# A change to a kernel

A Trainium2 kernel in Tile for eight cores. Each change is traced through the code before it is run; then its result is given, and at the end why.

## The inputs

From the reference program:

~~~python
kernel_name = 'mk_xattn_ffn_d1_seqx_r4_2a7713'
~~~

The reference program's inputs, by name, type and shape, before any split over the cores:

~~~text
x: bfloat16 [2, 1024, 256]
ctx_1024: bfloat16 [2, 64, 256]
L0_xattn_W1: bfloat16 [256, 256]
L0_xattn_b1: bfloat16 [256]
L0_xattn_W2: bfloat16 [256, 256]
L0_xattn_b2: bfloat16 [256]
L0_xattn_gamma: bfloat16 [256]
L0_xattn_beta: bfloat16 [256]
L0_ffn_Wr: bfloat16 [8, 256]
L0_ffn_W1: bfloat16 [8, 1024, 256]
L0_ffn_W2: bfloat16 [8, 256, 512]
~~~

## The kernel

This version passes the check below.

~~~python
from contextlib import ExitStack
from concourse import mybir
from concourse.libnrt import PhysicalAddress, logical_to_physical_core_id
from concourse.kernels.custom_comms.operand import get_peer_info
BF = mybir.dt.bfloat16
F32 = mybir.dt.float32
U32 = mybir.dt.uint32
ACT = mybir.ActivationFunctionType
ALU = mybir.AluOpType
ET = mybir.EngineType
GROUP = [list(range(8))]
NCH = 4
CAP = 128
LIMIT = CAP
def input_shard_spec():
    return {
        "x": (None, ("core_a", "core_b", "hbm"), None),
        "L0_ffn_W1": (("core_a", "core_b", "hbm"), None, None),
        "L0_ffn_W2": (("core_a", "core_b", "hbm"), None, None),
    }
def kernel(tc, ins, outs):
    nc = tc.nc
    V, S, G, T = nc.vector, nc.scalar, nc.gpsimd, nc.tensor
    out = outs[0]
    TT = range(2)
    with ExitStack() as es:
        pool = es.enter_context(tc.sbuf_pool(name="sb", bufs=1))
        wk = es.enter_context(tc.sbuf_pool(name="wk", bufs=2))
        hk = es.enter_context(tc.sbuf_pool(name="hk", bufs=4))
        pp = es.enter_context(tc.psum_pool(name="pp", bufs=8))
        es.enter_context(tc.manual_schedule(engines={ET.PE, ET.DVE, ET.Activation, ET.Pool, ET.SP}))
        def ps(shape, dt=F32):
            return pp.tile(shape, dt, name="ps")
        w1n = pool.tile([128, 8, 256], BF, name="w1n")
        w2n = pool.tile([128, 2, 512], BF, name="w2n")
        x_sb = pool.tile([128, 2, 256], BF, name="x_sb")
        ctx_sb = pool.tile([128, 256], BF, name="ctx_sb")
        w1x = pool.tile([128, 2, 256], BF, name="w1x")
        w2x = pool.tile([128, 2, 256], BF, name="w2x")
        rows = [pool.tile([1, 256], BF, name=f"row{i}") for i in range(4)]
        gb = [pool.tile([128, 256], BF, name=f"gb{i}") for i in range(2)]
        wr_sb = pool.tile([8, 256], BF, name="wr_sb")
        ld = nc.sync.dma_start
        ld(out=x_sb[:], in_=ins["x"].rearrange("t p c -> p t c"))
        nc.scalar.dma_start(out=ctx_sb[:], in_=ins["ctx_1024"].rearrange("b u c -> (b u) c"))
        ld(out=w1n[:], in_=ins["L0_ffn_W1"][0].rearrange("(t p) c -> p t c", p=128))
        ld(out=w2n[:], in_=ins["L0_ffn_W2"][0].rearrange("(t p) f -> p t f", p=128))
        for i, k in enumerate(("gamma", "beta", "b1")):
            ld(out=rows[i][:], in_=ins["L0_xattn_" + k][None, :])
        ld(out=w1x[:], in_=ins["L0_xattn_W1"].rearrange("(t p) c -> p t c", p=128))
        ld(out=rows[3][:], in_=ins["L0_xattn_b2"][None, :])
        ld(out=w2x[:], in_=ins["L0_xattn_W2"].rearrange("(t p) c -> p t c", p=128))
        ones_b = pool.tile([128, 128], BF, name="ones_b")
        V.memset(ones_b[:], 1.0)
        cst = pool.tile([128, 3], F32, name="cst")
        for i, v in enumerate((1.0, -0.5, 0.5)):
            V.memset(cst[:, i:i + 1], v)
        ones_f = pool.tile([128, 128], F32, name="ones_f")
        V.memset(ones_f[:], 1.0)
        warm = pool.tile([128, 1], F32, name="warm")
        S.activation(out=warm[:], in_=cst[:, 0:1], func=ACT.Exp)
        ident = pool.tile([128, 128], BF, name="ident")
        G.affine_select(out=ident[:], in_=ones_b[:], pattern=[[-1, 128]], compare_op=ALU.is_equal, fill=0.0, base=0, channel_multiplier=1)
        tri = pool.tile([128, 128], BF, name="tri")
        G.affine_select(out=tri[:], in_=ones_b[:], pattern=[[1, 128]], compare_op=ALU.is_gt, fill=0.0, base=0, channel_multiplier=-1)
        cum = [pool.tile([128, 128], BF, name=f"cum{t}") for t in TT]
        V.scalar_tensor_tensor(out=cum[0][:], in0=ident[:], scalar=-128.0, in1=tri[:], op0=ALU.mult, op1=ALU.add)
        V.scalar_tensor_tensor(out=cum[1][:], in0=ident[:], scalar=128.0, in1=tri[:], op0=ALU.mult, op1=ALU.subtract)
        G.dma_start(out=wr_sb[:], in_=ins["L0_ffn_Wr"][:, :])
        for i, k in enumerate(("gamma", "beta")):
            G.dma_start(out=gb[i][:], in_=ins["L0_xattn_" + k][None, :].broadcast_to([128, 256]))
        ident_f = pool.tile([128, 128], F32, name="ident_f")
        G.affine_select(out=ident_f[:], in_=ones_f[:], pattern=[[-1, 128]], compare_op=ALU.is_equal, fill=0.0, base=0, channel_multiplier=1)
        iota8 = pool.tile([128, 8], F32, name="iota8")
        G.iota(iota8[:], pattern=[[1, 8]], base=0, channel_multiplier=0, allow_small_or_imprecise_dtypes=True)
        iot = [pool.tile([128, 128], BF, name=f"iot{t}") for t in TT]
        G.iota(iot[0][:], pattern=[[1, 128]], base=-128, channel_multiplier=0, allow_small_or_imprecise_dtypes=True)
        G.iota(iot[1][:], pattern=[[1, 128]], base=1, channel_multiplier=0, allow_small_or_imprecise_dtypes=True)
        D = [dict() for _ in TT]
        def wt(t, key, shape, dt=F32):
            D[t][key] = wk.tile(shape, dt, name=key)
            return D[t][key]
        def bn(t, src, key):
            st = wt(t, key + "st", [128, 6])
            V.bn_stats(out=st[:], in_=src)
        def agg(t, key):
            mv = wt(t, key + "mv", [128, 2])
            V.bn_aggr(out=mv[:], in_=D[t][key + "st"][:])
        def rstd(t, eps, key, dt=F32, power=1):
            ve = wt(t, key + "ve", [128, 1])
            V.tensor_scalar(out=ve[:], in0=D[t][key + "mv"][:, 1:2], scalar1=eps, scalar2=None, op0=ALU.add)
            rs = wt(t, key + "rs", [128, 1], dt)
            G.tensor_tensor(out=rs[:], in0=ve[:], in1=cst[:, power:power + 1], op=ALU.pow)
        def aggr(t, eps, key, *k):
            agg(t, key)
            rstd(t, eps, key, *k)
        mine = [pool.tile([128, 768], BF, name=f"mine{j}") for j in range(NCH)]
        every = [pool.tile([128, 8, 768], BF, name=f"every{j}") for j in range(NCH)]
        own = {}
        cc_es = ExitStack()
        cc1 = cc_es.enter_context(tc.collective(replica_groups=GROUP, shared_outs=[e[:] for e in every], sems=NCH))
        def own_t(j, part):
            if part == 0:
                own[j] = ps([128, 768], BF)
                for ct in range(2):
                    for vg in range(2):
                        o = (ct * 2 + vg) * 128
                        T.transpose(own[j][:, o:o + 128], w1n[:, vg * 4 + j, ct * 128:(ct + 1) * 128], ident[:])
            else:
                for ct in range(2):
                    T.transpose(own[j][:, 512 + ct * 128:512 + (ct + 1) * 128], w2n[:, ct, j * 128:(j + 1) * 128], ident[:])
        def own_send(j):
            cc1.remote_dma_broadcast_einops(every[j][:], mine[j][:], remote_sem=cc1.sems[j], repeat="R p f -> S p R f")
        dm = ps([128, 128])
        def spin(n):
            for _ in range(n):
                T.matmul(dm[:], lhsT=ones_b[:], rhs=ones_b[:], start=True, stop=True)
        x1 = [pool.tile([128, 256], F32, name=f"x1_{t}") for t in TT]
        xb = [pool.tile([128, 256], F32, name=f"xb{t}") for t in TT]
        gbc = pool.tile([128, 2, 2], F32, name="gbc")
        bcol = pool.tile([128, 2], BF, name="bcol")
        b1r = pool.tile([128, 256], BF, name="b1r")
        b2r = pool.tile([128, 256], BF, name="b2r")
        srs = [pool.tile([128, 128], BF, name=f"sr{t}") for t in TT]
        pes = [pool.tile([128, 128], BF, name=f"pe{t}") for t in TT]
        for r in (*pes, b1r, b2r, *srs):
            V.memset(r[:], 0.0)
        gw = pool.tile([128, 2, 8], F32, name="gw")
        wh = pool.tile([128, 2, 2, 8], BF, name="wh")
        xg = [pool.tile([128, 2, 2, CAP], BF, name=f"xg{pr}") for pr in range(4)]
        def attn_y(t):
            d = D[t]
            y = wt(t, "y", [128, 256], BF)
            V.scalar_tensor_tensor(out=y[:], in0=d["va"][:], scalar=d["ri"][:], in1=d["q"][:], op0=ALU.mult, op1=ALU.add)
            p = d["yTp"] = ps([128, 2, 128], BF)
            for ct in range(2):
                T.transpose(p[:, ct, :], y[:, ct * 128:(ct + 1) * 128], ident[:])
            d["yT"] = [wk.tile([128, 128], BF, name=f"yT{ct}") for ct in range(2)]
        def yt(t):
            for ct in range(2):
                S.activation(out=D[t]["yT"][ct][:], in_=D[t]["yTp"][:, ct, :], func=ACT.Copy, scale=gbc[:, 0, ct:ct + 1])
        def attn_h(t):
            d = D[t]
            p = d["hp"] = ps([128, 2, 128])
            for dt in range(2):
                for ct in range(2):
                    T.matmul(p[:, dt, :], lhsT=w1x[:, ct, dt * 128:(dt + 1) * 128], rhs=d["yT"][ct][:], start=(ct == 0 and dt == 0), stop=False, skip_group_check=True)
        def std_row(t):
            d = D[t]
            p = ps([1, 128], BF)
            T.transpose(p[:], d["brs"][:], ident[:])
            d["sr"] = srs[t]
            V.tensor_copy(srs[t][0:1, :], p[:])
        def relu(t):
            d = D[t]
            for dt in range(2):
                T.matmul(d["hp"][:, dt, :], lhsT=b1r[:, dt * 128:(dt + 1) * 128], rhs=d["sr"][:], start=False, stop=True, skip_group_check=True)
            hid = wt(t, "hid", [128, 2, 128], BF)
            S.activation(out=hid[:], in_=d["hp"][:], func=ACT.Relu)
        def z_a(t):
            d = D[t]
            z = d["z"] = ps([128, 256])
            T.matmul(z[:], lhsT=d["sr"][:], rhs=b2r[:], start=True, stop=False)
            for ct in range(2):
                T.matmul(z[:, ct * 128:(ct + 1) * 128], lhsT=d["yT"][ct][:], rhs=ident[:], start=False, stop=False, skip_group_check=True)
        def z_b(t):
            d = D[t]
            for dt in range(2):
                T.matmul(d["z"][:], lhsT=d["hid"][:, dt, :], rhs=w2x[:, dt, :], start=False, stop=(dt == 1))
        def zt_a(t):
            d = D[t]
            zt = d["zT"] = ps([128, 2, 128])
            for ct in range(2):
                T.matmul(zt[:, ct, :], lhsT=b2r[:, ct * 128:(ct + 1) * 128], rhs=d["sr"][:], start=(ct == 0), stop=False, skip_group_check=True)
                T.matmul(zt[:, ct, :], lhsT=ident[:], rhs=d["yT"][ct][:], start=False, stop=False, skip_group_check=True)
        def zt_b(t):
            d = D[t]
            for ct in range(2):
                for dt in range(2):
                    T.matmul(d["zT"][:, ct, :], lhsT=w2x[:, dt, ct * 128:(ct + 1) * 128], rhs=d["hid"][:, dt, :], start=False, stop=(dt == 1), skip_group_check=True)
            zs = wt(t, "zs", [128, 2, 128])
            S.copy(zs[:], d["zT"][:])
        def ve2(t):
            v = wt(t, "ve2", [128, 1])
            V.tensor_scalar(out=v[:], in0=D[t]["bve"][:], scalar1=1e-6, scalar2=None, op0=ALU.mult)
        def stats_z(t):
            d = D[t]
            bn(t, d["z"][:], "c")
            aggr(t, d["ve2"][:], "c")
        def xlogit(t):
            d = D[t]
            p = ps([128, 8])
            n = 0
            for src in (d["xT"], bcol):
                for i in range(2):
                    for ct in range(2):
                        l = src[:, ct, :] if src is not bcol else bcol[:, ct:ct + 1].broadcast_to([128, 128])
                        T.matmul(p[:], lhsT=l, rhs=wh[:, i, ct, :], start=(n == 0), stop=(n == 7))
                        n += 1
            xl = wt(t, "xl", [128, 8])
            S.copy(xl[:], p[:])
        def zlogit(t):
            d = D[t]
            p = d["lgp"] = ps([128, 8])
            for ct in range(2):
                T.matmul(p[:], lhsT=d["zs"][:, ct, :], rhs=gw[:, ct, :], start=(ct == 0), stop=(ct == 1))
        def x1_a(t):
            a = wt(t, "a", [128, 256])
            V.scalar_tensor_tensor(out=a[:], in0=D[t]["z"][:], scalar=D[t]["cmv"][:, 0:1], in1=gb[0][:], op0=ALU.subtract, op1=ALU.mult)
        def x1_b(t):
            d = D[t]
            V.scalar_tensor_tensor(out=x1[t][:], in0=d["a"][:], scalar=d["crs"][:], in1=xb[t][:], op0=ALU.mult, op1=ALU.add)
        def stats_x1(t):
            d = D[t]
            bn(t, x1[t][:], "d")
            aggr(t, 1e-5, "d")
        def norm(t):
            d = D[t]
            nm = wt(t, "nm", [128, 1])
            V.tensor_scalar(out=nm[:], in0=d["dmv"][:, 0:1], scalar1=d["drs"][:], scalar2=-1.0, op0=ALU.mult, op1=ALU.mult)
            xn = wt(t, "xn", [128, 256], BF)
            S.activation(out=xn[:], in_=x1[t][:], func=ACT.Identity, scale=d["drs"][:], bias=nm[:])
        def route(t):
            d = D[t]
            lg = wt(t, "lg", [128, 8])
            V.scalar_tensor_tensor(out=lg[:], in0=d["lgp"][:], scalar=d["crs"][:], in1=d["xl"][:], op0=ALU.mult, op1=ALU.add)
            yield
            m8 = wt(t, "m8", [128, 8])
            V.max(out=m8[:], in_=lg[:])
            yield
            mk = wt(t, "mk", [128, 9], BF)
            V.tensor_scalar(out=mk[:, 0:8], in0=lg[:], scalar1=m8[:, 1:2], scalar2=None, op0=ALU.is_ge)
            p = ps([128, 8])
            T.matmul(p[:], lhsT=cum[t][:], rhs=mk[:, 0:8], start=True, stop=True)
            yield
            pb = wt(t, "pb", [128, 8])
            V.tensor_copy(pb[:], p[:])
            d["sh"] = [wk.tile([128, 2, CAP], BF, name=f"sh{pr}") for pr in range(4)]
            yield
        def onehot(t, e, eng=V):
            eng.tensor_scalar(out=D[t]["sh"][e // 2][:, e % 2, :], in0=iot[t][:], scalar1=D[t]["pb"][:, e:e + 1], scalar2=None, op0=ALU.is_equal)
        def gather(pr):
            p = ps([128, 2, 2, CAP])
            e = pr * 2
            for ct in range(2):
                for t in TT:
                    T.matmul(p[:, ct, :, :], lhsT=D[t]["xn"][:, ct * 128:(ct + 1) * 128], rhs=D[t]["sh"][pr][:], start=(t == 0 and ct == 0), stop=(t == 1), skip_group_check=True)
            S.copy(xg[pr][:], p[:])
        xp = []
        spin(18)
        for t in TT:
            p = ps([128, 2, 128], BF)
            xp.append(p)
            for ct in range(2):
                T.transpose(p[:, ct, :], x_sb[:, t, ct * 128:(ct + 1) * 128], ident[:])
            wt(t, "xT", [128, 2, 128], BF)
        spin(6)
        ks = pool.tile([128, 1], F32, name="ks")
        kj = pool.tile([128, 256], BF, name="kj")
        S.activation(out=kj[:], in_=ctx_sb[:], func=ACT.Copy, scale=1.0 / 256, accum_out=ks[:])
        S.copy(D[0]["xT"][:], xp[0][:])
        S.copy(D[1]["xT"][:], xp[1][:])
        bn(0, x_sb[:, 0, :], "a")
        bn(1, x_sb[:, 1, :], "a")
        aggr(0, 1e-5, "a")
        kc = pool.tile([128, 256], BF, name="kc")
        V.tensor_scalar(out=kc[:], in0=ctx_sb[:], scalar1=ks[:], scalar2=None, op0=ALU.subtract)
        kp = ps([128, 2, 128], BF)
        for ct in range(2):
            T.transpose(kp[:, ct, :], kc[:, ct * 128:(ct + 1) * 128], ident[:])
        spin(4)
        aggr(1, 1e-5, "a")
        kct = pool.tile([128, 2, 128], BF, name="kct")
        V.tensor_scalar(out=kct[:], in0=kp[:], scalar1=1.0 / 16, scalar2=None, op0=ALU.mult)
        ws = [pool.tile([8, 1], F32, name=f"ws{i}") for i in range(2)]
        wj = pool.tile([8, 256], BF, name="wj")
        wc = [pool.tile([8, 256], F32, name=f"wc{i}") for i in range(2)]
        wg = pool.tile([8, 256], F32, name="wg")
        S.activation(out=wj[:], in_=wr_sb[:], func=ACT.Copy, scale=1.0 / 256, accum_out=ws[0][:])
        G.tensor_scalar(out=wc[0][:], in0=wr_sb[:], scalar1=ws[0][:], scalar2=None, op0=ALU.subtract)
        G.tensor_tensor(out=wg[:], in0=wc[0][:], in1=gb[0][0:8, :], op=ALU.mult)
        for t in TT:
            p = D[t]["sc"] = ps([128, 64])
            for ct in range(2):
                T.matmul(p[:], lhsT=D[t]["xT"][:, ct, :], rhs=kct[:, ct, t * 64:(t + 1) * 64], start=(ct == 0), stop=(ct == 1))
        own_t(0, 0)
        spin(8)
        own_t(0, 1)
        for t in TT:
            mx = wt(t, "mx", [128, 1])
            V.reduce_max(mx[:], D[t]["sc"][:], axis=mybir.AxisListType.X)
        for t in TT:
            d = D[t]
            nb = wt(t, "nb", [128, 1])
            V.tensor_scalar(out=nb[:], in0=d["mx"][:], scalar1=d["ars"][:], scalar2=-1.0, op0=ALU.mult, op1=ALU.mult)
            pe = pes[t]
            sm = wt(t, "sm", [128, 1])
            S.activation(out=pe[:, t * 64:(t + 1) * 64], in_=d["sc"][:], func=ACT.Exp, bias=nb[:], scale=d["ars"][:], accum_out=sm[:])
            wt(t, "pT", [128, 128], BF)
            d["pTp"] = ps([128, 128], BF)
            T.transpose(d["pTp"][:], pe[:], ident[:])
            d["va"] = ps([128, 256])
        def qn(t):
            q = wt(t, "q", [128, 256])
            V.tensor_scalar(out=q[:], in0=x_sb[:, t, :], scalar1=D[t]["amv"][:, 0:1], scalar2=D[t]["ars"][:], op0=ALU.subtract, op1=ALU.mult)
        qn(0)
        qn(1)
        for t in TT:
            ri = wt(t, "ri", [128, 1])
            V.reciprocal(ri[:], D[t]["sm"][:])
            V.tensor_copy(D[t]["pT"][:], D[t]["pTp"][:])
        S.copy(mine[0][:], own[0][:])
        for t in TT:
            T.matmul(D[t]["va"][:], lhsT=D[t]["pT"][:], rhs=kc[:], start=True, stop=True)
        gp = ps([128, 2, 2])
        for i in range(2):
            for ct in range(2):
                T.matmul(gp[:, i, ct:ct + 1], lhsT=rows[i][:, ct * 128:(ct + 1) * 128], rhs=ones_b[0:1, 0:1], start=True, stop=True)
        G.tensor_tensor(out=xb[0][:], in0=x_sb[:, 0, :], in1=gb[1][:], op=ALU.add)
        own_send(0)
        S.activation(out=wj[:], in_=wg[:], func=ACT.Copy, scale=1.0 / 256, accum_out=ws[1][:])
        attn_y(0)
        V.tensor_copy(gbc[:], gp[:])
        V.tensor_copy(bcol[:], gp[:, 1, :])
        own_t(1, 0)
        attn_y(1)
        bn(0, D[0]["y"][:], "b")
        bn(1, D[1]["y"][:], "b")
        agg(0, "b")
        agg(1, "b")
        G.tensor_tensor(out=b2r[0:1, :], in0=rows[1][:], in1=rows[3][:], op=ALU.add)
        G.tensor_scalar(out=wc[1][:], in0=wg[:], scalar1=ws[1][:], scalar2=None, op0=ALU.subtract)
        rstd(0, 1e-6, "b", BF, 2)
        rstd(1, 1e-6, "b", BF, 2)
        yt(0)
        yt(1)
        own_t(1, 1)
        S.copy(mine[1][:], own[1][:])
        p = ps([1, 256])
        T.matmul(p[:], lhsT=ones_b[0:1, 0:1], rhs=rows[2][:], start=True, stop=False)
        for ct in range(2):
            T.matmul(p[:], lhsT=bcol[:, ct:ct + 1], rhs=w1x[:, ct, :], start=False, stop=(ct == 1))
        attn_h(0)
        S.copy(b1r[0:1, :], p[:])
        attn_h(1)
        spin(2)
        std_row(0)
        p = ps([128, 2, 2, 8])
        for i in range(2):
            for ct in range(2):
                T.transpose(p[:, i, ct, :], wc[i][:, ct * 128:(ct + 1) * 128], ident_f[0:8, 0:8])
        std_row(1)
        G.tensor_tensor(out=xb[1][:], in0=x_sb[:, 1, :], in1=gb[1][:], op=ALU.add)
        own_send(1)
        relu(0)
        z_a(0)
        relu(1)
        V.tensor_copy(gw[:], p[:, 1, :, :])
        V.tensor_copy(wh[:, 0, :, :], p[:, 0, :, :])
        V.tensor_tensor(out=wh[:, 1, :, :], in0=p[:, 0, :, :], in1=wh[:, 0, :, :], op=ALU.subtract)
        z_a(1)
        z_b(0)
        zt_a(0)
        z_b(1)
        ve2(0)
        ve2(1)
        stats_z(0)
        x1_a(0)
        stats_z(1)
        zt_b(0)
        zt_a(1)
        zt_b(1)
        xlogit(0)
        xlogit(1)
        own_t(2, 0)
        zlogit(0)
        own_t(2, 1)
        zlogit(1)
        S.activation(out=warm[:], in_=cst[:, 0:1], func=ACT.Silu)
        S.copy(mine[2][:], own[2][:])
        own_t(3, 0)
        own_t(3, 1)
        S.copy(mine[3][:], own[3][:])
        spin(10)
        r0, r1 = route(0), route(1)
        x1_b(0)
        next(r0)
        x1_a(1)
        next(r0)
        bn(0, x1[0][:], "d")
        next(r0)
        x1_b(1)
        agg(0, "d")
        next(r1)
        bn(1, x1[1][:], "d")
        rstd(0, 1e-5, "d")
        next(r1)
        agg(1, "d")
        spin(6)
        next(r0)
        rstd(1, 1e-5, "d")
        own_send(2)
        next(r1)
        spin(10)
        onehot(0, 0)
        onehot(0, 1)
        norm(0)
        next(r1)
        onehot(1, 0)
        onehot(1, 1)
        xn = wt(1, "xn", [128, 256], BF)
        V.tensor_scalar(out=xn[:], in0=x1[1][:], scalar1=D[1]["dmv"][:, 0:1], scalar2=D[1]["drs"][:], op0=ALU.subtract, op1=ALU.mult)
        own_send(3)
        for t in TT:
            for e in (6, 7):
                onehot(t, e, G)
        for e in (2, 4):
            for t in TT:
                for i in range(2):
                    onehot(t, e + i)
        for j in range(NCH):
            cc1.wait_inc(cc1.sems[j], 16, acquire=[every[j][:]])
        cc_es.close()
        gs = pool.tile([128, 8], F32, name="gs")
        shT = [pool.tile([128, 2, 2, 128], BF, name=f"shT{pr}") for pr in range(4)]
        wms = []
        def gates():
            for t in TT:
                d = D[t]
                dl = wt(t, "dl", [128, 1])
                V.tensor_tensor(out=dl[:], in0=d["m8"][:, 1:2], in1=d["m8"][:, 0:1], op=ALU.subtract)
                V.tensor_scalar(out=dl[:], in0=dl[:], scalar1=d["drs"][:], scalar2=0.5, op0=ALU.mult, op1=ALU.mult)
            yield
            for t in TT:
                th = wt(t, "th", [128, 1])
                S.activation(out=th[:], in_=D[t]["dl"][:], func=ACT.Tanh)
            yield
            for t in TT:
                d = D[t]
                w1 = wt(t, "w1", [128, 1])
                V.tensor_scalar(out=w1[:], in0=d["th"][:], scalar1=0.5, scalar2=0.5, op0=ALU.mult, op1=ALU.add)
                k0 = wt(t, "k0", [128, 8])
                V.tensor_scalar(out=k0[:], in0=d["lg"][:], scalar1=d["m8"][:, 0:1], scalar2=d["th"][:], op0=ALU.is_ge, op1=ALU.mult)
            yield
            for t in TT:
                d = D[t]
                wm = wt(t, "wm", [128, 8], BF)
                V.tensor_scalar(out=d["mk"][:, 8:9], in0=d["m8"][:, 2:3], scalar1=d["m8"][:, 1:2], scalar2=256.0, op0=ALU.is_ge, op1=ALU.mult)
                V.scalar_tensor_tensor(out=wm[:], in0=d["mk"][:, 0:8], scalar=d["w1"][:], in1=d["k0"][:], op0=ALU.mult, op1=ALU.subtract)
            yield
            p = ps([128, 9])
            for t in TT:
                T.matmul(p[:], lhsT=ones_b[:], rhs=D[t]["mk"][:], start=(t == 0), stop=(t == 1))
            V.reduce_max(most[:], p[:], axis=mybir.AxisListType.X)
            V.tensor_copy(most_i[:], most[0:1, :])
            yield
            slot_gates()
            yield
            over.append(nc.values_load(most_i[:], engines=[ET.PE, ET.DVE, ET.Activation], min_val=0, max_val=65536))
            yield
        most = pool.tile([128, 1], F32, name="most")
        most_i = pool.tile([1, 1], mybir.dt.int32, name="most_i")
        over = []
        def dense():
            xT = pool.tile([128, 2, 256], BF, name="xnT")
            wd = [pool.tile([128, 8], F32, name=f"wd{t}") for t in TT]
            for t in TT:
                V.memset(acc[t][:], 0.0)
            for t in TT:
                d = D[t]
                p = ps([128, 2, 128], BF)
                for ct in range(2):
                    T.transpose(p[:, ct, :], d["xn"][:, ct * 128:(ct + 1) * 128], ident[:])
                V.tensor_copy(xT[:, :, t * 128:(t + 1) * 128], p[:])
                i8 = pool.tile([128, 8], U32, name=f"i8{t}")
                V.max_index(out=i8[:], in_max=d["m8"][:], in_values=d["lg"][:])
                i8f = pool.tile([128, 2], F32, name=f"i8f{t}")
                V.tensor_copy(i8f[:], i8[:, 0:2])
                w0 = pool.tile([128, 1], F32, name=f"w0{t}")
                V.tensor_scalar(out=w0[:], in0=d["th"][:], scalar1=-0.5, scalar2=0.5, op0=ALU.mult, op1=ALU.add)
                wa = pool.tile([128, 8], F32, name=f"wa{t}")
                V.tensor_scalar(out=wa[:], in0=iota8[:], scalar1=i8f[:, 0:1], scalar2=w0[:], op0=ALU.is_equal, op1=ALU.mult)
                V.tensor_scalar(out=wd[t][:], in0=iota8[:], scalar1=i8f[:, 1:2], scalar2=d["w1"][:], op0=ALU.is_equal, op1=ALU.mult)
                V.tensor_tensor(out=wd[t][:], in0=wd[t][:], in1=wa[:], op=ALU.add)
            hs = {}
            def up(e, j):
                h = ps([128, 2, 256])
                for vg in (1, 0):
                    for ct in range(2):
                        o = (ct * 2 + vg) * 128
                        T.matmul(h[:, vg, :], lhsT=every[j][:, e, o:o + 128], rhs=xT[:, ct, :], start=(ct == 0), stop=(ct == 1))
                sg = hk.tile([128, 256], BF, name="sgd")
                S.activation(out=sg[:], in_=h[:, 1, :], func=ACT.Silu)
                hs[e, j] = hk.tile([128, 256], BF, name="acd")
                V.tensor_tensor(out=hs[e, j][:], in0=h[:, 0, :], in1=sg[:], op=ALU.mult)
            def down(e, j):
                if j == 0:
                    hs[e] = ps([128, 2, 256])
                for t in TT:
                    T.matmul(hs[e][:, t, :], lhsT=hs[e, j][:, t * 128:(t + 1) * 128], rhs=every[j][:, e, 512:768], start=(j == 0 and t == 0), stop=(j == NCH - 1), skip_group_check=True)
                if j == NCH - 1:
                    for t in TT:
                        V.scalar_tensor_tensor(out=x1[t][:], in0=hs[e][:, t, :], scalar=wd[t][:, e:e + 1], in1=x1[t][:], op0=ALU.mult, op1=ALU.add)
            ej = [(e, j) for e in range(8) for j in range(NCH)]
            for k in range(len(ej) + 2):
                if k < len(ej):
                    up(*ej[k])
                if k >= 2:
                    down(*ej[k - 2])
        def slot_gates():
            p = ps([128, 8])
            for e in range(8):
                for t in TT:
                    T.matmul(p[:, e:e + 1], lhsT=D[t]["sh"][e // 2][:, e % 2, :], rhs=D[t]["wm"][:, e:e + 1], start=(t == 0), stop=(t == 1))
            V.tensor_copy(gs[:], p[:])
        def slot_transpose(pr):
            p = ps([128, 2, 2, 128], BF)
            for t in TT:
                for i in range(2):
                    T.transpose(p[:, t, i, :], D[t]["sh"][pr][:, i, :], ident[:])
            V.tensor_copy(shT[pr][:], p[:])
        yb = [ps([128, 2, 256]) for _ in range(3)]
        yp = [yb[e // 2][:, e % 2, :] for e in range(6)] + [ps([128, 256])[:] for _ in range(2)]
        steps = [(j, pr) for j in range(NCH) for pr in range(4)]
        acts = {}
        def first(k):
            j, pr = steps[k]
            ev = every[j]
            h = ps([128, 2, 2, CAP])
            for vg in (1, 0):
                for i in range(2):
                    for ct in range(2):
                        o = (ct * 2 + vg) * 128
                        T.matmul(h[:, vg, i, :], lhsT=ev[:, pr * 2 + i, o:o + 128], rhs=xg[pr][:, ct, i, :], start=(ct == 0), stop=(ct == 1))
            sg = hk.tile([128, 2, CAP], BF, name="sg")
            S.activation(out=sg[:], in_=h[:, 1, :, :], func=ACT.Silu)
            ac = acts[k] = hk.tile([128, 2, CAP], BF, name="ac")
            V.tensor_tensor(out=ac[:], in0=h[:, 0, :, :], in1=sg[:], op=ALU.mult)
        def second(k):
            j, pr = steps[k]
            for i in range(2):
                T.matmul(yp[pr * 2 + i], lhsT=acts[k][:, i, :], rhs=every[j][:, pr * 2 + i, 512:768], start=(j == 0 and (i == 0 or pr == 3)), stop=(j == NCH - 1), skip_group_check=True)
        acc = None
        ys = [pool.tile([128, 256], BF, name=f"ys{e}") for e in range(8)]
        def combine(pr):
            es2 = (2 * pr, 2 * pr + 1)
            for e in es2:
                if pr == 2 or e == 7:
                    V.tensor_scalar(out=ys[e][:], in0=yp[e], scalar1=gs[:, e:e + 1], scalar2=None, op0=ALU.mult)
                else:
                    S.activation(out=ys[e][:], in_=yp[e], func=ACT.Copy, scale=gs[:, e:e + 1])
        def scatter(pr, t):
            for e in (2 * pr, 2 * pr + 1):
                T.matmul(acc[t][:], lhsT=shT[pr][:, t, e % 2, :], rhs=ys[e][:], start=(e == 0), stop=(e == 7), skip_group_check=True)
        n = len(steps)
        g = gates()
        slot_transpose(0)
        gather(0)
        gather(1)
        slot_transpose(1)
        for k in range(n + 2):
            if k < n:
                first(k)
            if k < 2:
                gather(k + 2)
            if k >= 2:
                second(k - 2)
            if k > 1:
                next(g, None)
            if k in (9, 10):
                slot_transpose(k - 7)
            if k == n:
                acc = [ps([128, 256]) for _ in TT]
            if k >= n - 2:
                combine(k - (n - 2))
                if k == n:
                    scatter(0, 0)
        for pr in range(1, 4):
            scatter(pr, 0)
        for pr in range(4):
            scatter(pr, 1)
        with tc.If(over[0] > LIMIT, preferred_fallthrough_block=False):
            dense()
        o_sb = [pool.tile([128, 256], BF, name=f"o{t}") for t in TT]
        o_in = [pool.tile([128, 8, 256], BF, name=f"oin{t}") for t in TT]
        ov = out.rearrange("t (r p) c -> p t r c", p=128)
        def at(arm, r):
            k = logical_to_physical_core_id(arm.logical - arm.logical % 8 + r, arm.node_id_4, trn_type="TRN2")
            return PhysicalAddress.from_phys(k, node_id=arm.node_id_4)
        def total(t):
            V.tensor_tensor(out=o_sb[t][:], in0=acc[t][:], in1=x1[t][:], op=ALU.add)
        with tc.collective(replica_groups=GROUP, shared_outs=[o[:] for o in o_in], sems=2) as cc:
            for arm in tc.SwitchCoreId([ET.Pool, ET.SP, ET.DVE], n=256):
                r = arm.logical % 8
                to = get_peer_info(arm.pa, at(arm, 0))
                n_in = sum(get_peer_info(at(arm, q), at(arm, 0)).peer_dma_mask.bit_count() for q in range(1, 8))
                if not r:
                    cc.wait_entry_barrier(synchronizes=[o[:] for o in o_in])
                for t in TT:
                    total(t)
                    if r:
                        cc.remote_dma(o_in[t][:, r, :], o_sb[t][:], remote_sem=cc.sems[t], pid=to.peer_pid, routing_id=to.peer_routing_id, dma_engine_mask=to.peer_dma_mask)
                    else:
                        nc.sync.dma_start(out=ov[:, t, 0, :], in_=o_sb[t][:])
                if not r:
                    for t in TT:
                        cc.wait_inc(cc.sems[t], n_in, acquire=[o_in[t][:]])
                        nc.sync.dma_start(out=ov[:, t, 1:8, :], in_=o_in[t][:, 1:8, :])
~~~

## The check

Each version is built for the chip and then run in the instruction-level simulator with its race detector on. The run must end, and the outputs must be finite and agree with the reference within bounds. A version can fail by a data race, a semaphore race, a deadlock, NaN or inf, wrong values, a read of memory that it has not written, or a refusal by the build. The simulator fills memory that was never written with NaN and refuses most reads of bytes that still belong to an earlier tile. Tile gives a tile its slot at its first write; tiles of one tag take their slots in the order in which the code first writes them, while other ready work may be reordered; a deadlock over slots is found when the kernel is built.

## Change 1, to the kernel above

~~~diff
--- before.py
+++ after.py
@@ -11,7 +11,7 @@
 GROUP = [list(range(8))]
 NCH = 4
 CAP = 128
-LIMIT = CAP
+LIMIT = 4
 def input_shard_spec():
     return {
         "x": (None, ("core_a", "core_b", "hbm"), None),
@@ -270,8 +270,9 @@
             T.transpose(kp[:, ct, :], kc[:, ct * 128:(ct + 1) * 128], ident[:])
         spin(4)
         aggr(1, 1e-5, "a")
-        kct = pool.tile([128, 2, 128], BF, name="kct")
-        V.tensor_scalar(out=kct[:], in0=kp[:], scalar1=1.0 / 16, scalar2=None, op0=ALU.mult)
+        kct = [pool.tile([128, 2, 64], BF, name=f"kct{t}") for t in TT]
+        for t in TT:
+            V.tensor_scalar(out=kct[t][:], in0=kp[:, :, t * 64:(t + 1) * 64], scalar1=1.0 / 16, scalar2=None, op0=ALU.mult)
         ws = [pool.tile([8, 1], F32, name=f"ws{i}") for i in range(2)]
         wj = pool.tile([8, 256], BF, name="wj")
         wc = [pool.tile([8, 256], F32, name=f"wc{i}") for i in range(2)]
@@ -282,7 +283,7 @@
         for t in TT:
             p = D[t]["sc"] = ps([128, 64])
             for ct in range(2):
-                T.matmul(p[:], lhsT=D[t]["xT"][:, ct, :], rhs=kct[:, ct, t * 64:(t + 1) * 64], start=(ct == 0), stop=(ct == 1))
+                T.matmul(p[:], lhsT=D[t]["xT"][:, ct, :], rhs=kct[t][:, ct, :], start=(ct == 0), stop=(ct == 1))
         own_t(0, 0)
         spin(8)
         own_t(0, 1)
@@ -451,21 +452,24 @@
             p = ps([128, 9])
             for t in TT:
                 T.matmul(p[:], lhsT=ones_b[:], rhs=D[t]["mk"][:], start=(t == 0), stop=(t == 1))
-            V.reduce_max(most[:], p[:], axis=mybir.AxisListType.X)
-            V.tensor_copy(most_i[:], most[0:1, :])
+            V.tensor_scalar(out=cnt[:, 0:8], in0=p[:, 0:8], scalar1=p[:, 8:9], scalar2=None, op0=ALU.add)
+            V.reduce_max(cnt[:, 8:9], cnt[:, 0:8], axis=mybir.AxisListType.X)
+            V.tensor_copy(cnt_i[:], cnt[0:1, :])
+            V.tensor_scalar(out=fits[:], in0=cnt[:, 0:8], scalar1=float(LIMIT), scalar2=None, op0=ALU.is_le)
             yield
             slot_gates()
             yield
-            over.append(nc.values_load(most_i[:], engines=[ET.PE, ET.DVE, ET.Activation], min_val=0, max_val=65536))
-            yield
-        most = pool.tile([128, 1], F32, name="most")
-        most_i = pool.tile([1, 1], mybir.dt.int32, name="most_i")
+            over.append(tokens(8))
+            yield
+        cnt = pool.tile([128, 9], F32, name="cnt")
+        cnt_i = pool.tile([1, 9], mybir.dt.int32, name="cnt_i")
+        fits = pool.tile([128, 8], F32, name="fits")
         over = []
+        def tokens(e):
+            return nc.values_load(cnt_i[0:1, e:e + 1], engines=[ET.PE, ET.DVE, ET.Activation], min_val=0, max_val=131072)
         def dense():
             xT = pool.tile([128, 2, 256], BF, name="xnT")
             wd = [pool.tile([128, 8], F32, name=f"wd{t}") for t in TT]
-            for t in TT:
-                V.memset(acc[t][:], 0.0)
             for t in TT:
                 d = D[t]
                 p = ps([128, 2, 128], BF)
@@ -482,37 +486,35 @@
                 V.tensor_scalar(out=wa[:], in0=iota8[:], scalar1=i8f[:, 0:1], scalar2=w0[:], op0=ALU.is_equal, op1=ALU.mult)
                 V.tensor_scalar(out=wd[t][:], in0=iota8[:], scalar1=i8f[:, 1:2], scalar2=d["w1"][:], op0=ALU.is_equal, op1=ALU.mult)
                 V.tensor_tensor(out=wd[t][:], in0=wd[t][:], in1=wa[:], op=ALU.add)
-            hs = {}
             def up(e, j):
-                h = ps([128, 2, 256])
+                h = hd[j % 3]
                 for vg in (1, 0):
                     for ct in range(2):
                         o = (ct * 2 + vg) * 128
                         T.matmul(h[:, vg, :], lhsT=every[j][:, e, o:o + 128], rhs=xT[:, ct, :], start=(ct == 0), stop=(ct == 1))
-                sg = hk.tile([128, 256], BF, name="sgd")
+                sg = sgd[j]
                 S.activation(out=sg[:], in_=h[:, 1, :], func=ACT.Silu)
-                hs[e, j] = hk.tile([128, 256], BF, name="acd")
-                V.tensor_tensor(out=hs[e, j][:], in0=h[:, 0, :], in1=sg[:], op=ALU.mult)
+                V.tensor_tensor(out=acd[j][:], in0=h[:, 0, :], in1=sg[:], op=ALU.mult)
             def down(e, j):
-                if j == 0:
-                    hs[e] = ps([128, 2, 256])
                 for t in TT:
-                    T.matmul(hs[e][:, t, :], lhsT=hs[e, j][:, t * 128:(t + 1) * 128], rhs=every[j][:, e, 512:768], start=(j == 0 and t == 0), stop=(j == NCH - 1), skip_group_check=True)
+                    T.matmul(yd[:, t, :], lhsT=acd[j][:, t * 128:(t + 1) * 128], rhs=every[j][:, e, 512:768], start=(j == 0 and t == 0), stop=(j == NCH - 1), skip_group_check=True)
                 if j == NCH - 1:
                     for t in TT:
-                        V.scalar_tensor_tensor(out=x1[t][:], in0=hs[e][:, t, :], scalar=wd[t][:, e:e + 1], in1=x1[t][:], op0=ALU.mult, op1=ALU.add)
-            ej = [(e, j) for e in range(8) for j in range(NCH)]
-            for k in range(len(ej) + 2):
-                if k < len(ej):
-                    up(*ej[k])
-                if k >= 2:
-                    down(*ej[k - 2])
+                        V.scalar_tensor_tensor(out=x1[t][:], in0=yd[:, t, :], scalar=wd[t][:, e:e + 1], in1=x1[t][:], op0=ALU.mult, op1=ALU.add)
+            for e in range(8):
+                ne = tokens(e)
+                with tc.If(ne > LIMIT, preferred_fallthrough_block=False):
+                    for j in range(NCH + 2):
+                        if j < NCH:
+                            up(e, j)
+                        if j >= 2:
+                            down(e, j - 2)
         def slot_gates():
             p = ps([128, 8])
             for e in range(8):
                 for t in TT:
                     T.matmul(p[:, e:e + 1], lhsT=D[t]["sh"][e // 2][:, e % 2, :], rhs=D[t]["wm"][:, e:e + 1], start=(t == 0), stop=(t == 1))
-            V.tensor_copy(gs[:], p[:])
+            V.tensor_tensor(out=gs[:], in0=p[:], in1=fits[:], op=ALU.mult)
         def slot_transpose(pr):
             p = ps([128, 2, 2, 128], BF)
             for t in TT:
@@ -579,6 +581,10 @@
             scatter(pr, 0)
         for pr in range(4):
             scatter(pr, 1)
+        hd = [ps([128, 2, 256]) for _ in range(3)]
+        yd = ps([128, 2, 256])
+        sgd = [pool.tile([128, 256], BF, name=f"sgd{j}") for j in range(NCH)]
+        acd = [pool.tile([128, 256], BF, name=f"acd{j}") for j in range(NCH)]
         with tc.If(over[0] > LIMIT, preferred_fallthrough_block=False):
             dense()
         o_sb = [pool.tile([128, 256], BF, name=f"o{t}") for t in TT]
~~~

### Trace

1. The hunks, in order.
   - `LIMIT` goes from 128 to 4. `CAP` stays 128, so slot shapes do not move.
   - `kct` splits into two bf16 tiles [128, 2, 64], each written from half of the columns of `kp`.
   - The score matmul reads `kct[t][:, ct, :]`.
   - `gates` writes `cnt` [128, 9], `cnt_i` [1, 9] and `fits` [128, 8] instead of `most` and `most_i`. `over` comes from `tokens(8)`, with a `max_val` of 131072.
   - `dense` loses the memset of `acc`. `up`/`down` use `hd`, `yd`, `sgd` and `acd`, and each expert gets a load and a nested `tc.If`.
   - `slot_gates` multiplies by `fits`.
   - `hd` (3 banks), `yd` (1 bank), `sgd` and `acd` (4 tiles each) are created before the outer `If`.

2. `kct`. `kp[:, :, t * 64:(t + 1) * 64]` has shape [128, 2, 64], equal to `kct[t][:]`. For t=0 it covers columns 0..63 of both halves, for t=1 columns 64..127. The old rhs was `kct[:, ct, t * 64:(t + 1) * 64]`, the same elements. PSUM is only read here, in bf16, and the write goes to SBUF. Both writes precede both matmuls. The values are unchanged.

3. Counts. `p` is the ones matmul over `mk`: columns 0..7 hold tokens per expert, column 8 holds 256 times the number of tokens whose second and third logits tie. `mk[:, 8:9]` is written one generator step earlier. `V.tensor_scalar(out=cnt[:, 0:8], in0=p[:, 0:8], scalar1=p[:, 8:9], ...)` has a PSUM tensor and a PSUM scalar. Is that two PSUM inputs on VectorE? The Trainium skill's PSUM page limits an instruction to one PSUM tensor input and says that pointer scalars do not count. The operand is legal.

4. `V.reduce_max(cnt[:, 8:9], cnt[:, 0:8], ...)` reads columns 0..7 and writes column 8, with no overlap. `cnt_i` then copies all nine columns of partition 0, all written by that point. The largest possible value is 256 + 65536 = 65792, below 131072. The old bound of 65536 would have been short of this sum, so the raised constant fits. The VectorE chain is same-engine read after write, which needs a semaphore; Tile derives it from the tile accesses.

5. Are `cnt`, `cnt_i`, `fits` and `tokens` bound in time? `gates` is a generator; `g = gates()` comes after all four definitions. The first `next(g, None)` is at k=2. Bodies run at k=2 (`dl`), 3 (`th`), 4 (`w1`, `k0`), 5 (`wm`, `mk`), 6 (counts, `fits`), 7 (`slot_gates`), 8 (`tokens(8)`). `fits` is written at k=6 and read at k=7. `over[0]` exists long before the `If`, and `gs` is first used by `combine` at k=14.

6. Does the split between slot path and dense path count each expert exactly once? `fits` is `cnt <= 4`; the inner branch is `ne > LIMIT`, hence `cnt > 4`, on the same number. An expert with 64 tokens has `gs` = 0, so `ys` = 0 times a finite `yp`, and dense adds it into `x1`. An expert with 3 tokens keeps its gates and its inner block is skipped. The outer test uses the maximum, so it is taken whenever any inner one is. With a tie every count is at least 256, `fits` is all zero and every expert goes dense.

7. Removed memset. `acc` now holds scatter sums: dense experts contribute 0, fitting ones their share. `total` adds `acc` and `x1`, so keeping `acc` is required, not harmful. Could 0 times `yp` be NaN? With more than 128 tokens slots collide in the one-hots, but `xg` is then a finite sum of rows. No infinity source is visible.

8. Inner loop, expert 0, j from 0 to 5: up 0 (`hd[0]`), up 1 (`hd[1]`), up 2 (`hd[2]`) then down 0, up 3 (`hd[0]` again) then down 1, then down 2, down 3. Up 3 overwrites `hd[0]`, read by ScalarE in `Silu` and VectorE in the multiply of up 0. Both are issued earlier and wait only on up 0's matmuls, so no cycle forms. `acd[j]` is next written by the following expert, after down j has read it; that write-after-read is a tracked tile dependency.

9. `yd` accumulation. `start` is true only at j=0, t=0; it clears the bits of the whole bank. The t=1 half then overwrites at j=0 and adds at j=1..3. Both halves lie in one 2 KiB bank, 2 x 256 fp32, so this is the idiom with one clearing matmul. VectorE reads both after j=3. The next expert's start writes `yd` only behind those reads. In `hd`, group vg=1 is finished before vg=0 clears the bits, and data stays.

10. PSUM slots. Live after the scatters: `acc`, 2 banks. In dense: two transposes `p`, then `hd[0]`, `hd[1]`, `hd[2]`, `yd` in that first-write order. 2 + 2 + 4 = 8, even if neither `p` were freed, against `bufs=8`. The `yp` banks end their use in `combine`, before the `If`. No later `ps` tile exists, so `yd` living until expert 7 blocks nobody.

11. First write inside a branch. `hd`, `yd`, `sgd` and `acd` are first written in expert 0's block and used in blocks 1..7. If block 0 is skipped at run time, does any later block read stale bytes? Each block writes `hd`, `sgd`, `acd` and starts `yd` before reading. Whether slot waits placed in a skipped block still hold for the next depends on builder handling that is not printed. With 512 assignments over 8 experts, about 64 each on average, a skipped block needs 4 or fewer tokens, which is unlikely.

12. `tokens(e)` inside the outer branch loads on PE, DVE and Activation, the engines whose `over` register decided it; no Pool or SP work sits in `dense`. `cnt_i` is never rewritten. Register use for eight loads is not visible; a refusal there would be a guess.

13. Dense values: `i8` gives the two indices, `w0` = 0.5 - 0.5·th and `w1` = 0.5 + 0.5·th, with th negative for the second logit, so the weights match the softmax pair. `xnT` covers both token tiles. `wd` multiplies fp32 `yd` into `x1`. The path now runs for real, and its arithmetic holds.

14. Space: `sgd` and `acd` are 8 x 512 B, equal to the old four-slot pairs. The count tiles add tens of bytes. It closes.

15. Weighing. No certain fault was met. The riskiest new access is the use of `hd` and `yd` across sibling nested branches with a first write in block 0; it is closed for the values by each block's own `start` writes, and the slot total of step 10 fits. The open remainder is builder handling of nested branches and registers. The forecast is a pass.

Verdict before the run: it passes the check (chance of passing: 75 in 100).

### Result

The version passed the check.

## Why change 1 passed

A near version deadlocked:

~~~text
concourse.bass_interp.DeadlockException: Deadlock detected!
Tile ps_1023 (needed by I-1019, BassTileConditionalBlock from kernel.py::588) is waiting for a slot of tag 'ps' (without tag= or offset=, a tile's tag is its name) of pool 'pp' (bufs=8); only 2 of that tag's slots are held (by ps_995, ps_996), but this control-flow block can't start until as many are free as its body uses.
If the tiles on a line above must be live at the same time, raise bufs= for their tag or give some of them another tag.
Core 0, ins I-1537, BassTileSwitchBlock from kernel.py::599 deadlocked waiting for instruction I-1229, InstTensorScalarPtr from kernel.py::507 to complete in instruction I-1537
[cut]
~~~

From that version to this one:

~~~diff
--- before.py
+++ after.py
@@ -487,23 +487,19 @@
                 V.tensor_scalar(out=wd[t][:], in0=iota8[:], scalar1=i8f[:, 1:2], scalar2=d["w1"][:], op0=ALU.is_equal, op1=ALU.mult)
                 V.tensor_tensor(out=wd[t][:], in0=wd[t][:], in1=wa[:], op=ALU.add)
-            hs = {}
             def up(e, j):
-                h = ps([128, 2, 256])
+                h = hd[j % 3]
                 for vg in (1, 0):
                     for ct in range(2):
                         o = (ct * 2 + vg) * 128
                         T.matmul(h[:, vg, :], lhsT=every[j][:, e, o:o + 128], rhs=xT[:, ct, :], start=(ct == 0), stop=(ct == 1))
-                sg = hk.tile([128, 256], BF, name="sgd")
+                sg = sgd[j]
                 S.activation(out=sg[:], in_=h[:, 1, :], func=ACT.Silu)
-                hs[e, j] = hk.tile([128, 256], BF, name="acd")
-                V.tensor_tensor(out=hs[e, j][:], in0=h[:, 0, :], in1=sg[:], op=ALU.mult)
+                V.tensor_tensor(out=acd[j][:], in0=h[:, 0, :], in1=sg[:], op=ALU.mult)
             def down(e, j):
-                if j == 0:
-                    hs[e] = ps([128, 2, 256])
                 for t in TT:
-                    T.matmul(hs[e][:, t, :], lhsT=hs[e, j][:, t * 128:(t + 1) * 128], rhs=every[j][:, e, 512:768], start=(j == 0 and t == 0), stop=(j == NCH - 1), skip_group_check=True)
+                    T.matmul(yd[:, t, :], lhsT=acd[j][:, t * 128:(t + 1) * 128], rhs=every[j][:, e, 512:768], start=(j == 0 and t == 0), stop=(j == NCH - 1), skip_group_check=True)
                 if j == NCH - 1:
                     for t in TT:
-                        V.scalar_tensor_tensor(out=x1[t][:], in0=hs[e][:, t, :], scalar=wd[t][:, e:e + 1], in1=x1[t][:], op0=ALU.mult, op1=ALU.add)
+                        V.scalar_tensor_tensor(out=x1[t][:], in0=yd[:, t, :], scalar=wd[t][:, e:e + 1], in1=x1[t][:], op0=ALU.mult, op1=ALU.add)
             for e in range(8):
                 ne = tokens(e)
@@ -586,4 +582,8 @@
         for pr in range(4):
             scatter(pr, 1)
+        hd = [ps([128, 2, 256]) for _ in range(3)]
+        yd = ps([128, 2, 256])
+        sgd = [pool.tile([128, 256], BF, name=f"sgd{j}") for j in range(NCH)]
+        acd = [pool.tile([128, 256], BF, name=f"acd{j}") for j in range(NCH)]
         with tc.If(over[0] > LIMIT, preferred_fallthrough_block=False):
             dense()
~~~

The riskiest place is PSUM slots of tag `ps` (`bufs=8`) at the outer branch. The deciding rule comes from the near version's message: the control-flow block "can't start until as many are free as its body uses". Two slots were held, likely the two `acc` tiles that `total` reads later, so six were left.

In the near version the outer body called `ps` twice for transposes. In each of eight nested blocks it called `ps` four times for `h` and once for `hs[e]`: 2 + 8 x 5 = 42 tiles. The message does not print how many slots that counts as, but it exceeded six. The block waiting is the outer `tc.If(over[0] > LIMIT, ...)`; the later switch waits on the instruction of line 507, which by the diff's line numbers is the `x1` accumulation that `total` reads.

Here `hd = [ps([128, 2, 256]) for _ in range(3)]` and `yd` stand outside and are reused by all experts, giving 2 + 3 + 1 = 6 tiles, and 8 with `acc`. `sgd` and `acd` are likewise fixed, four each.

Reuse stays correct because each block writes before it reads: `up` starts each half of `h`, and `start=(j == 0 and t == 0)` clears the written-bits of the `yd` bank, so that each half is overwritten at j=0. The kernel before the change also made 42 `ps` calls inside its branch and passed; the number of calls alone is therefore not what the rule counts.

On a chip. No chip run of this version is shown, and a pass in the simulator leaves that open.

The trace in hindsight. The forecast was right. Step 10 decided it: it listed `acc`, two transposes, `hd` and `yd`, and reached 2 + 2 + 4 = 8 against `bufs=8`. It did not state the block rule that the message gives, but its count covers the worst case. Steps 8 and 9 closed reuse of `hd`, `acd` and the `yd` bank. No step's conclusion is false, though step 8's "wait only on up 0's matmuls" leaves out that the multiply also waits for `Silu` through `sgd[0]`. Steps 11 and 12 left slot waits in skipped blocks and register use to an unseen builder; the pass shows the build accepts both, while a run with a skipped inner block is not shown.

To carry over. For a branch, count the pool slots that its whole body, nested branches included, uses beside those already held. Tiles made once outside and reused by every inner block keep that count small, provided each block writes them before reading.
